# Chunked layer-norm statistics in the hidden-table pipeline of layer 0, and the short last chunk

A Trainium2 kernel in Tile, reviewed for correctness before it was run.

## The reference

~~~python
import numpy as np
import jax
import jax.numpy as jnp
def _softmax(x, axis=-1):
    return jax.nn.softmax(x, axis=axis)
def _gelu(x):
    return jax.nn.gelu(x, approximate=True)
def _silu(x):
    return jax.nn.silu(x)
def _sigmoid(x):
    return jax.nn.sigmoid(x)
def _layernorm(x, axis=-1, eps=1e-05):
    m = jnp.mean(x, axis=axis, keepdims=True)
    v = jnp.var(x, axis=axis, keepdims=True)
    return (x - m) / jnp.sqrt(v + eps)
def _scatter_add(tgt, idx, src, axis=0):
    return tgt.at[idx].add(src)
def _segment_sum(src, seg, n):
    return jax.ops.segment_sum(src, seg, n)
kernel_name = 'mk_gnn_preln_d2_gnn_r8_21e7b8'
def setup_inputs(seed: int=0):
    np.random.seed(seed)
    _w = jnp.asarray
    def _rec_inputs():
        import jax
        import jax.numpy as jnp
        _gk = jax.random.key(seed)
        x = -0.0002117 + 1 * jax.random.normal(jax.random.fold_in(_gk, 1), (12500, 256), jnp.float32)
        src = jax.random.randint(jax.random.fold_in(_gk, 2), (200000,), 0, 12500, jnp.int32)
        dst = jnp.minimum((12500 * jax.random.uniform(jax.random.fold_in(_gk, 3), (200000,)) ** 2.0).astype(jnp.int32), 99999)
        _o = jnp.argsort(dst, stable=True)
        src = src[_o]
        dst = dst[_o]
        edge_weight = jax.random.uniform(jax.random.fold_in(_gk, 13), (200000,), jnp.float32, 0.0, 1)
        edge_weight1 = jax.random.uniform(jax.random.fold_in(_gk, 14), (200000, 1), jnp.float32, 0.0, 1)
        return (x, src, dst, edge_weight, edge_weight1)
    x, src, dst, edge_weight, edge_weight1 = _rec_inputs()
    def _L0_gnn_setup():
        import jax, jax.numpy as jnp
        import numpy as np
        N_NODES = 12500
        N_EDGES = 400000
        IN_DIM = 256
        OUT_DIM = 256
        key = jax.random.key(seed)
        k1, k2, k3, k4, k5 = jax.random.split(key, 5)
        x = jax.random.normal(k1, (N_NODES, IN_DIM), dtype=jnp.float32)
        limit = np.sqrt(6.0 / (IN_DIM + OUT_DIM)).astype(np.float32)
        weight = jax.random.uniform(k2, (IN_DIM, OUT_DIM), dtype=jnp.float32, minval=-limit, maxval=limit)
        values = jax.random.uniform(k3, (N_EDGES,), dtype=jnp.float32)
        row = jnp.sort(jax.random.randint(k4, (N_EDGES,), 0, N_NODES, dtype=jnp.int32))
        col = jax.random.randint(k5, (N_EDGES,), 0, N_NODES, dtype=jnp.int32)
        return {'x': x, 'weight': weight, 'values': values, 'row': row, 'col': col}
    _L0_gnn_all = _L0_gnn_setup()
    _L0_gnn_in = {k: v for k, v in _L0_gnn_all.items() if k in ('weight',)}
    del _L0_gnn_all
    def _L1_gnn_setup():
        import jax, jax.numpy as jnp
        import numpy as np
        BS = 512
        EMBED = 256
        NHEAD = 8
        HDIM = EMBED // NHEAD
        E = BS * BS
        def _xavier(key, shape):
            lim = float(np.sqrt(6.0 / (shape[0] + shape[1])))
            return jax.random.uniform(key, shape, jnp.float32, -lim, lim)
        key = jax.random.key(seed)
        ks = jax.random.split(key, 6)
        feats = jax.random.normal(ks[0], (BS, EMBED), jnp.float32)
        dst = jnp.repeat(jnp.arange(BS), BS)
        src = jnp.tile(jnp.arange(BS), BS)
        edge_index = jnp.stack([src, dst], axis=1).astype(jnp.int32)
        edge_attr = jnp.zeros((E, 1), jnp.float32)
        return {'feats': feats, 'edge_index': edge_index, 'edge_attr': edge_attr, 'Wq': _xavier(ks[1], (EMBED, EMBED)), 'bq': jnp.zeros((EMBED,), jnp.float32), 'Wk': _xavier(ks[2], (EMBED, EMBED)), 'bk': jnp.zeros((EMBED,), jnp.float32), 'Wv': _xavier(ks[3], (EMBED, EMBED)), 'bv': jnp.zeros((EMBED,), jnp.float32), 'Wo': _xavier(ks[4], (EMBED, EMBED)), 'bo': jnp.zeros((EMBED,), jnp.float32)}
    _L1_gnn_all = _L1_gnn_setup()
    _L1_gnn_in = {k: v for k, v in _L1_gnn_all.items() if k in ('Wq', 'bq', 'Wk', 'bk', 'Wv', 'bv', 'Wo', 'bo')}
    del _L1_gnn_all
    return {'x': x, 'src': src, 'dst': dst, 'edge_weight': edge_weight, 'edge_weight1': edge_weight1, 'L0_gnn_weight': _L0_gnn_in['weight'], 'L1_gnn_Wq': _L1_gnn_in['Wq'], 'L1_gnn_bq': _L1_gnn_in['bq'], 'L1_gnn_Wk': _L1_gnn_in['Wk'], 'L1_gnn_bk': _L1_gnn_in['bk'], 'L1_gnn_Wv': _L1_gnn_in['Wv'], 'L1_gnn_bv': _L1_gnn_in['bv'], 'L1_gnn_Wo': _L1_gnn_in['Wo'], 'L1_gnn_bo': _L1_gnn_in['bo']}
def reference(x, src, dst, edge_weight, edge_weight1, L0_gnn_weight, L1_gnn_Wq, L1_gnn_bq, L1_gnn_Wk, L1_gnn_bk, L1_gnn_Wv, L1_gnn_bv, L1_gnn_Wo, L1_gnn_bo):
    import jax
    import jax.numpy as jnp
    def _L0_gnn_ref(x, weight, values, row, col):
        import jax, jax.numpy as jnp
        import numpy as np
        N_NODES = 12500
        N_EDGES = 400000
        IN_DIM = 256
        OUT_DIM = 256
        h = x @ weight
        msgs = values[:, None] * h[col]
        out = jax.ops.segment_sum(msgs, row, num_segments=N_NODES)
        return out
    def _L1_gnn_ref(feats, edge_index, edge_attr, Wq, bq, Wk, bk, Wv, bv, Wo, bo):
        import jax, jax.numpy as jnp
        import numpy as np
        BS = 512
        EMBED = 256
        NHEAD = 8
        HDIM = EMBED // NHEAD
        E = BS * BS
        def _xavier(key, shape):
            lim = float(np.sqrt(6.0 / (shape[0] + shape[1])))
            return jax.random.uniform(key, shape, jnp.float32, -lim, lim)
        bs = feats.shape[0]
        scale = 1.0 / np.sqrt(HDIM)
        q = (feats @ Wq.T + bq).reshape(bs, NHEAD, HDIM).transpose(1, 0, 2)
        k = (feats @ Wk.T + bk).reshape(bs, NHEAD, HDIM).transpose(1, 0, 2)
        v = (feats @ Wv.T + bv).reshape(bs, NHEAD, HDIM).transpose(1, 0, 2)
        r, c = (edge_index[:, 0], edge_index[:, 1])
        qe = q[:, c, :]
        ke = k[:, r, :]
        ve = v[:, r, :]
        sim = jnp.einsum('hed,hed->eh', qe, ke) * scale
        m = jax.ops.segment_max(sim, c, num_segments=bs)
        p = jnp.exp(sim - m[c])
        s = jax.ops.segment_sum(p, c, num_segments=bs)
        attn = p / s[c]
        out_e = attn.T[..., None] * ve
        out_e = out_e.transpose(1, 0, 2).reshape(-1, NHEAD * HDIM)
        agg = jax.ops.segment_sum(out_e, c, num_segments=bs)
        return agg @ Wo.T + bo
    edge_index_t = jnp.stack([src, dst], axis=1)
    h = jnp.maximum(_layernorm(x, axis=-1), 0.0)
    x = x + _L0_gnn_ref(h, L0_gnn_weight, edge_weight, src, dst)
    h = jnp.maximum(_layernorm(x, axis=-1), 0.0)
    x = x + _L1_gnn_ref(h, edge_index_t, edge_weight1, L1_gnn_Wq, L1_gnn_bq, L1_gnn_Wk, L1_gnn_bk, L1_gnn_Wv, L1_gnn_bv, L1_gnn_Wo, L1_gnn_bo)
    return x
_drawn_inputs = setup_inputs
def setup_inputs(seed=0):
    import zlib
    import numpy as np
    out = dict(_drawn_inputs(seed))
    spreads = {'L1_gnn_bq': (0.0, 2.0),
     'L1_gnn_bk': (0.0, 2.0),
     'L1_gnn_bv': (0.0, 0.316),
     'L1_gnn_bo': (0.0, 0.316)}
    factors = {'L1_gnn_Wq': 8.0, 'L1_gnn_Wk': 8.0}
    for name, (base, spread) in spreads.items():
        noise = np.random.default_rng([zlib.crc32(name.encode()), seed]).standard_normal(out[name].shape)
        drawn = base * np.exp(spread * noise) if base else spread * noise
        out[name] = jnp.asarray(drawn.astype(out[name].dtype))
    for name, factor in factors.items():
        out[name] = (out[name] * factor).astype(out[name].dtype)
    return out
~~~

## The kernel before

This version read memory that it had not written, or went out of bounds:

~~~text
RuntimeError: Attempt to read data for sbuf tensor mv4_342 (id: 75) accessed memory that's partially uninitialized
~~~

Parts that the change does not touch are left out, as marked.

~~~python
import math
from contextlib import ExitStack
import concourse.bass as bass
from concourse import mybir
from concourse.masks import make_identity
F32 = mybir.dt.float32
I32 = mybir.dt.int32
U8 = mybir.dt.uint8
I16 = mybir.dt.int16
ALU = mybir.AluOpType
AF = mybir.ActivationFunctionType
AX = mybir.AxisListType
PSUM = bass.MemoryType.PSUM
DRAM = bass.MemoryType.DRAM
N, E, D, H, DH = 12500, 200000, 256, 8, 32
P = 128
G = 512
W = G // P
NG = (E + G - 1) // G
NBLK = (NG + P - 1) // P
TAIL = E - (NG - 1) * G
NPT = 3
NS = NPT * P
NB = 8
LAG = NB + 3
PRE = 3
ZC = 20
PRE0 = 4
HC = 4
BIAS = 49152
SB = 4
SMT = ((-1, 0), (1, 1), (1, 2), (2, 2), (3, 0), (3, 0), (3, 2), (3, 2), (3, 2), (4, 0))
NQ = (N + P - 1) // P
QL, QS = 3, 3
NBT = (NG + NB - 1) // NB
NJ, CB, CJ = 98, 2, 7
NR0 = P * NJ
PL, JL = N // NJ, N % NJ
QW = 80
OL, OU = 2, 3
PACE = N ** 0.5 / NG
END = NG + LAG + 6
MA = QW + 2
NEG = -3.0e38
EPS = 1e-5
SW = 125
SCALE = float(DH) ** -0.5
def blk(g):
    return g // P, g % P
class Gnn:
    def __init__(self, tc, ins, out):
        self.tc, self.nc, self.i, self.out = tc, tc.nc, ins, out
    def consts(self, cp):
        nc = self.nc
        self.ident = cp.tile([P, P], F32, name="ident")
        make_identity(nc, self.ident)
        it = cp.tile([P, P], I32, name="it")
        nc.gpsimd.iota(it, pattern=[[1, P]], base=0, channel_multiplier=0)
        self.iof = cp.tile([P, P], F32, name="iof")
        nc.vector.tensor_copy(self.iof, it)
        ic = cp.tile([P, 1], I32, name="ic")
        nc.gpsimd.iota(ic, pattern=[[1, 1]], base=0, channel_multiplier=1)
        self.pcol = cp.tile([P, 1], F32, name="pcol")
        nc.vector.tensor_copy(self.pcol, ic)
        self.npcol = cp.tile([P, 1], F32, name="npcol")
        nc.vector.tensor_scalar(self.npcol, self.pcol, -1.0, None, op0=ALU.mult)
        self.trash = cp.tile([P, 1], F32, name="trash")
        nc.vector.tensor_scalar(self.trash, self.pcol, float(N), None, op0=ALU.add)
        self.lower = cp.tile([P, P], F32, name="lower")
        nc.vector.tensor_scalar(self.lower, self.iof, self.pcol, None, op0=ALU.is_lt)
        nb = NB * H
        self.selg = cp.tile([nb, NB], F32, name="selg")
        self.selh = cp.tile([nb, H], F32, name="selh")
# ... lines 74 to 76 left out
        self.eps = cp.tile([P, 1], F32, name="eps")
        nc.vector.memset(self.eps, EPS)
    def sort_consts(self, it, ic):
        nc, kp = self.nc, self.k0
        ev = kp.tile([P, 1], I32, name="ev")
        nc.vector.tensor_scalar(ev, ic, 1, None, op0=ALU.bitwise_and)
        self.sgn = kp.tile([P, 1], F32, name="sgn")
        nc.vector.tensor_scalar(self.sgn, ev, -2.0, 1.0, op0=ALU.mult, op1=ALU.add)
        gr = kp.tile([P, P], I32, name="gr")
        nc.vector.tensor_scalar(gr, it, 1, None, op0=ALU.logical_shift_right)
        nc.vector.tensor_tensor(gr, gr, it, op=ALU.bitwise_xor)
        self.turn = kp.tile([P, 7, P], F32, name="turn")
        for j in range(7):
            bt = kp.tile([P, P], I32, name="bt", bufs=2)
            nc.vector.tensor_scalar(bt, gr, j, 1, op0=ALU.logical_shift_right, op1=ALU.bitwise_and)
            nc.vector.tensor_scalar(self.turn[:, j], bt, -2.0, 1.0, op0=ALU.mult, op1=ALU.add)
        self.iop = self.tp.tile([P, G], F32, name="iop")[:, :P]
# ... lines 94 to 107 left out
    def cols(self, rows, ng, outs):
        nc = self.nc
        pc = self.tp.tile([P, G], F32, name="tps", bufs=2).rearrange("p (w e) -> p w e", e=P)
# ... lines 111 to 114 left out
    def prep_a(self, b):
        nc, cp, wp = self.nc, self.kp, self.wp
        ng = min(P, NG - b * P)
        si = wp.tile([P, G], I32, name="si", bufs=1)
        self.load_group_rows(si, self.i["src"], b, True)
        di = wp.tile([P, G], I32, name="di", bufs=1)
        self.load_group_rows(di, self.i["dst"], b, True)
        ei = wp.tile([P, G], F32, name="W")
        self.load_group_rows(ei, self.i["edge_weight"], b, False)
        if b < NPT:
            ki = wp.tile([P, G], I32, name="ki", bufs=1)
# ... lines 126 to 128 left out
            K = wp.tile([P, G], F32, name="K")
# ... lines 130 to 132 left out
    def prep_c(self, b):
# ... lines 134 to 136 left out
        df = self.k0.tile([P, G], F32, name=f"df{b}")
        nc.vector.tensor_copy(df, di)
        self.df[b] = df
        gb = cp.tile([P, 7], F32, name=f"gb{b}")
# ... lines 141 to 150 left out
        gi = cp.tile([P, 7], I32, name=f"gi{b}")
        nc.vector.tensor_copy(gi, gb)
        self.gb[b], self.gi[b] = gb, gi
        sf = wp.tile([P, G], F32, name="sf", bufs=1)
        nc.vector.tensor_copy(sf, si)
        ci = self.csi[b] = cp.tile([P, P, W], I32, name=f"ci{b}")
# ... lines 157 to 159 left out
        sh = wp.tile([P, G], I16, name="sh", bufs=1)
        nc.vector.tensor_copy(sh, si)
        nc.sync.dma_start(self.SR[:ng], sh[:ng])
        l0 = self.l0r = self.k0.tile([P, G], F32, name="l0r")
        nc.vector.tensor_scalar(l0, df, gb[:, 0:1], None, op0=ALU.subtract)
        self.csf, self.cl0, self.cew = [self.k0.tile([P, P, W], F32, name=f"c{k}") for k in range(3)]
# ... lines 166 to 168 left out
    def sort(self, b):
        nc, wp, tp = self.nc, self.wp, self.tp
        K, V = self.KW
        def halves(v, flip):
            return v[:, :, 0], v[:, ::-1, 1] if flip else v[:, :, 1]
        def stage(d, flip=False, kp=None, vp=None, rows=False):
# ... lines 175 to 180 left out
            if kp is None:
                kp = tp.tile([P, G], F32, name="kp", bufs=1)[:, :G // 2].rearrange("p (n m) -> p n m", m=e)
# ... lines 183 to 185 left out
            if vp is None:
                vp = tp.tile([P, G], F32, name="vp", bufs=1)
                nc.scalar.copy(vp, V)
            m = wp.tile([P, G // 2], I32, name="m").rearrange("p (n m) -> p n m", m=e)
            nc.vector.tensor_tensor(m, a, kp, op=ALU.is_gt)
            K = wp.tile([P, G], F32, name="K")
# ... lines 192 to 200 left out
        def turned(t):
            ps = tp.tile([P, G], F32, name="tps", bufs=2)
            for w in range(W):
                nc.tensor.transpose(ps[:, w * P:(w + 1) * P], t[:, w * P:(w + 1) * P], self.ident)
            return ps
        for k in range(1, 10):
            stage(1 << (k - 1), True)
            yield
            for j in range(k - 2, -1, -1):
                stage(1 << j)
                yield
        for k in range(10, 17):
            kt, vt = turned(K), turned(V)
            K = wp.tile([P, G], F32, name="K")
            nc.vector.tensor_tensor(K.rearrange("p (w e) -> p w e", e=P), kt.rearrange("p (w e) -> p w e", e=P),
                                    self.turn[:, k - 10][:, None, :].to_broadcast([P, W, P]), op=ALU.mult)
            V = wp.tile([P, G], F32, name="W")
            nc.scalar.copy(V, vt)
            for j in range(k - 10, -1, -1):
                stage(1 << j, vp=vt if j == k - 10 else None, rows=True)
                yield
            if k == 16:
                break
            kt, vt = turned(K), turned(V)
            K = wp.tile([P, G], F32, name="K")
            nc.scalar.copy(K, kt)
            V = wp.tile([P, G], F32, name="W")
            nc.scalar.copy(V, vt)
            stage(G // 2, kp=kt, vp=vt)
            yield
            for j in range(7, -1, -1):
                stage(1 << j)
                yield
        k0 = self.k0
        dT = k0.tile([P, G], I32, name=f"dT{b}")
        ki = K.bitcast(I32)
        nc.vector.tensor_scalar(dT, ki, (1 << 14) - 1, None, op0=ALU.bitwise_and)
        sp = wp.tile([P, G], I32, name="sp", bufs=1)
        nc.vector.tensor_scalar(sp, ki, 14, None, op0=ALU.logical_shift_right)
        sf = wp.tile([P, G], F32, name="spf", bufs=1)
        nc.vector.tensor_copy(sf, sp)
        eT = k0.tile([P, G], F32, name=f"eT{b}")
        nc.scalar.copy(eT, V)
        yield
        rows = turned(sf)
        bc = wp.tile([P, 1], F32, name="bc", bufs=1)
        nc.vector.tensor_reduce(bc, rows, op=ALU.min, axis=AX.X)
        nc.vector.memset(bc[0:1], float(BIAS))
        gs = k0.tile([P, 1], I32, name=f"gs{b}")
        nc.vector.tensor_scalar(gs, bc, -float(BIAS), None, op0=ALU.add)
        br = tp.tile([P, G], F32, name="tps", bufs=2)[:, :P]
        nc.tensor.transpose(br, bc.to_broadcast([P, P]), self.ident)
        bs = wp.tile([P, P], F32, name="bs", bufs=1)
        nc.scalar.copy(bs, br)
        sT = k0.tile([P, G], F32, name=f"sT{b}")
        nc.vector.tensor_tensor(sT.rearrange("p (w e) -> p w e", e=P), sf.rearrange("p (w e) -> p w e", e=P),
                                br[:, None, :].to_broadcast([P, W, P]), op=ALU.subtract)
        yield
        cs = k0.tile([P, P], F32, name=f"cs{b}")
        nc.vector.memset(cs[:, 0:1], -1.0)
        nc.vector.tensor_sub(cs[:, 1:], bs[:, 1:], bs[:, :P - 1])
        fm = wp.tile([P, 4], F32, name="fm", bufs=1)
        nc.vector.tensor_reduce(fm[:, 0:1], cs, op=ALU.max, axis=AX.X)
        nc.vector.tensor_scalar(cs, cs, self.pcol, None, op0=ALU.is_equal)
        nc.vector.tensor_reduce(fm[:, 1:2], sT, op=ALU.max, axis=AX.X)
        nc.vector.tensor_scalar(fm[:, 2:3], bs[:, P - 1:], float(N - P + BIAS), None, op0=ALU.is_lt)
        nc.vector.tensor_scalar(fm[:, 3:4], fm[:, 1:2], float(P - 1), None, op0=ALU.is_gt)
        nc.vector.tensor_scalar(fm[:, 0:1], fm[:, 0:1], float(P), None, op0=ALU.is_gt)
        nc.vector.tensor_tensor(fm[:, 2:3], fm[:, 2:3], fm[:, 3:4], op=ALU.max)
        nc.vector.tensor_tensor(self.fl[:, b, 0:1], fm[:, 0:1], fm[:, 2:3], op=ALU.max)
        self.part[b] = dT, eT, sT, gs, cs
    def layernorm_relu(self, xt, h, r=P):
        mv = self.ln_stats(xt, r)
        sd = self.ln_root(mv, r)
        self.ln_scale(sd, mv, r)
        self.ln_norm(xt, h, sd, r)
    def ln_stats(self, xt, r):
        nc, wp = self.nc, self.wp
        st = wp.tile([P, 6], F32, name="st")
        nc.vector.bn_stats(st[:r], xt[:r])
        mv = wp.tile([P, 2], F32, name="mv", bufs=5)
        nc.vector.bn_aggr(mv[:r], st[:r])
        return mv
    def ln_root(self, mv, r):
        sd = self.wp.tile([P, 2], F32, name="sd", bufs=5)
        self.nc.scalar.activation(sd[:r, 0:1], mv[:r, 1:2], AF.Sqrt, bias=self.eps[:r])
        return sd
    def ln_scale(self, sd, mv, r):
        nc = self.nc
        nc.vector.reciprocal(sd[:r, 0:1], sd[:r, 0:1])
        nc.vector.scalar_tensor_tensor(sd[:r, 1:2], mv[:r, 0:1], -1.0, sd[:r, 0:1], op0=ALU.mult, op1=ALU.mult)
    def ln_norm(self, xt, h, sd, r):
        self.nc.scalar.activation(h[:r], xt[:r], AF.Relu, bias=sd[:r, 1:2], scale=sd[:r, 0:1])
    def load_l0(self, g):
        nc, wp = self.nc, self.wp
        b, p = blk(g)
        v = nc.sync.value_load(self.gi[b][p:p + 1, 0:1], min_val=int((PACE * (g - OL - 1)) ** 2) - 2, max_val=N - P)
        hw = wp.tile([P, D], F32, name="hw")
        nc.sync.dma_start(hw, self.HW[bass.ds(v, P), :])
        sr = wp.tile([P, W, P], I16, name="sr")
        nc.sync.dma_start(sr.rearrange("p w e -> p (w e)"),
                          bass.AP(tensor=self.SR.tensor, offset=self.SR.offset + p * G, ap=[[0, P], [1, G]]))
        self.ld[g] = hw, sr
    def bank(self):
        return self.tp.tile([P, G], F32, name="pg", bufs=2)
    def group_l0(self, g):
        nc, wp = self.nc, self.wp
        p = blk(g)[1]
        hw, sr = self.ld.pop(g)
        S = wp.tile([P, W, P], F32, name="S", bufs=1)
        nc.vector.tensor_tensor(S, sr, self.csf[:, p, :, None].to_broadcast([P, W, P]), op=ALU.is_equal)
        oh = wp.tile([P, W, P], F32, name="oh0", bufs=1)
        cnt = wp.tile([P, W], F32, name="cnt", bufs=1)
        scr = wp.tile([P, P], F32, name="scr", bufs=1)
        for w in range(W):
            nc.vector.tensor_scalar(oh[:, w], self.iop, self.cl0[:, p, w:w + 1], self.cew[:, p, w:w + 1],
                                    op0=ALU.is_equal, op1=ALU.mult)
            nc.vector.scalar_tensor_tensor(scr, S[:, w], 1.0, self.lower, op0=ALU.mult, op1=ALU.mult,
                                           accum_out=cnt[:, w:w + 1])
        tr = wp.tile([P, W], F32, name="tr", bufs=1)
        nc.vector.tensor_scalar(tr, cnt, 0.0, self.trash, op0=ALU.is_gt, op1=ALU.mult)
        idx = wp.tile([P, W], I32, name="idx")
        nc.vector.tensor_tensor(idx, tr, self.csf[:, p], op=ALU.max)
        yield
        pct = self.bank().rearrange("p (w e) -> p w e", e=P)
        for w in range(W):
            nc.tensor.matmul(pct[:, w], oh[:, w], S[:, w], start=True, stop=True)
        ct = wp.tile([P, W, P], F32, name="ct", bufs=1)
        nc.scalar.copy(ct, pct)
        ms = wp.tile([P, W, D], F32, name="ms")
        for a in range(W // 2):
            pm = self.bank().rearrange("p (c d) -> p c d", d=D)
            for c in range(2):
                nc.tensor.matmul(pm[:, c], ct[:, 2 * a + c], hw, start=True, stop=True)
            nc.scalar.copy(ms[:, 2 * a:2 * a + 2], pm)
        for w in range(W):
            yield
            nc.gpsimd.indirect_dma_start(
                out=self.A[0], out_offset=bass.IndirectOffsetOnAxis(ap=idx[:, w:w + 1], axis=0),
                in_=ms[:, w], in_offset=None, compute_op=ALU.add)
    def hidden(self):
        nc, wp, tp = self.nc, self.wp, self.tp
        nt = (N + P - 1) // P
        X, Y, T, M, R = {}, {}, {}, {}, {}
        nch = (nt + HC - 1) // HC
        chunks = list(range(nch - 2, nch)) + list(range(nch - 2))
        seq = [i for c in chunks for i in range(c * HC, min(nt, (c + 1) * HC))]
        def rows(t, c):
            n = min(HC * P, N - c * HC * P) // P
            return t[c * HC * P:(c * HC + n) * P].rearrange("(k p) d -> p k d", p=P), n
        def load(c):
            X[c] = wp.tile([P, HC, D], F32, name="xh", bufs=3)
            v, n = rows(self.i["x"], c)
            nc.sync.dma_start(X[c][:, :n], v)
            if N - (c * HC + n) * P < P and n < HC:
                nc.sync.dma_start(X[c][:N % P, n], self.i["x"][N - N % P:N])
        def tile_of(i):
            return divmod(i, HC) + (min(P, N - i * P),)
        def last(i):
            return i % HC == HC - 1 or i == nt - 1
        def stats(i):
            c, j, r = tile_of(i)
            if j == 0:
                M[c] = wp.tile([P, HC, 2], F32, name="mv4")
            k = chunks.index(c) + 1
            if j == 1 and k < nch:
                load(chunks[k])
            st = wp.tile([P, 6], F32, name="st")
            nc.vector.bn_stats(st[:r], X[c][:r, j])
            nc.vector.bn_aggr(M[c][:r, j], st[:r])
            T[i] = {}
        def root(i):
            c, j, r = tile_of(i)
            if last(i):
                R[c] = wp.tile([P, HC, 2], F32, name="sd4")
                nc.scalar.activation(R[c][:, :j + 1, 0], M[c][:, :j + 1, 1], AF.Sqrt, bias=self.eps)
        def scale(i):
            c, j, r = tile_of(i)
            if last(i):
                m, a = M[c][:, :j + 1], R[c][:, :j + 1]
                nc.vector.reciprocal(a[:, :, 0], a[:, :, 0])
                nc.vector.scalar_tensor_tensor(a[:, :, 1], m[:, :, 0], -1.0, a[:, :, 0], op0=ALU.mult, op1=ALU.mult)
        def norm(i):
            c, j, r = tile_of(i)
            h = T[i]["h"] = wp.tile([P, D], F32, name="h", bufs=3)
            nc.gpsimd.tensor_scalar(h[:r], X[c][:r, j], R[c][:r, j, 0:1], R[c][:r, j, 1:2], op0=ALU.mult, op1=ALU.add)
        def turn(i):
            r = tile_of(i)[2]
            pt = T[i]["pt"] = tp.tile([P, 2, P], F32, name="pt", bufs=1)
            for k in range(2):
                nc.tensor.transpose(pt[:, k, :r], T[i]["h"][:r, k * P:(k + 1) * P], self.ident[:r, :r])
        def turned(i):
            r = tile_of(i)[2]
            ht = T[i]["ht"] = wp.tile([P, 2, P], F32, name="ht", bufs=3)
            nc.scalar.activation(ht[:, :, :r], T[i]["pt"][:, :, :r], AF.Relu)
        def mult(i):
            r = tile_of(i)[2]
            ph = T[i]["ph"] = self.bank()[:, :D]
            for k in range(2):
                nc.tensor.matmul(ph[:r], T[i]["ht"][:, k, :r], self.w0[:, k], start=(k == 0), stop=(k == 1))
        def put(i):
            c, j, r = tile_of(i)
            if j == 0:
                Y[c] = wp.tile([P, HC, D], F32, name="yh")
            nc.scalar.copy(Y[c][:r, j], T.pop(i)["ph"][:r])
            if j == HC - 1 or i == nt - 1:
                v, n = rows(self.HW, c)
                nc.sync.dma_start(v, Y[c][:, :n])
                if r < P:
                    nc.sync.dma_start(self.HW[N - r:N], Y[c][:r, n])
        load(chunks[0])
        q = HC + 1
        fs = ((turn, q + 1), (mult, q + 2), (norm, q), (scale, 1), (stats, 0), (root, 0), (turned, q + 1), (put, q + 2))
        for s in range(nt + q + 2):
            for f, k in fs:
                if 0 <= s - k < nt:
                    f(seq[s - k])
            yield
    def load_s(self, g):
        nc = self.nc
        b, p = blk(g)
        hg = self.hg[g] = self.wp.tile([P, W, D], F32, name="hg", bufs=PRE0 + 2)
        for w in range(W):
            nc.gpsimd.indirect_dma_start(out=hg[:, w], out_offset=None, in_=self.HW,
                                         in_offset=bass.IndirectOffsetOnAxis(ap=self.part[b][0][:, w * P + p:w * P + p + 1],
                                                                             axis=0))
    def onehot_s(self, g):
        b, p = blk(g)
        _, eT, sT, _, _ = self.part[b]
        oh = self.ohs[g] = self.wp.tile([P, W, P], F32, name="ohs")
        for w in range(W):
            c = slice(w * P + p, w * P + p + 1)
            self.nc.vector.tensor_scalar(oh[:, w], self.iop, sT[:, c], eT[:, c], op0=ALU.is_equal, op1=ALU.mult)
    def sum_s(self, g):
        nc = self.nc
        b, p = blk(g)
        oh, hg = self.ohs.pop(g), self.hg.pop(g)
        pg = self.pgs[g] = self.bank()[:, :D]
        for w in range(W):
            if p and w == W - 1:
                nc.tensor.matmul(pg[0:1], self.part[b][4][:, p:p + 1], self.wn[g - 1], start=False, stop=False)
            nc.tensor.matmul(pg, oh[:, w], hg[:, w], start=(w == 0), stop=(w == W - 1))
        self.wn.pop(g - 1, None)
    def window_s(self, g):
        b, p = blk(g)
        v = self.base[g] = self.nc.sync.value_load(self.part[b][3][p:p + 1, 0:1], min_val=0, max_val=N - 1)
        tw = self.tw[g] = self.wp.tile([P, D], F32, name="tw", bufs=4)
        self.nc.sync.dma_start(tw, self.A[b][bass.ds(v, P), :])
    def carry_s(self, g):
        if g % P < P - 1:
            wn = self.wn[g] = self.wp.tile([P, D], F32, name="wn")
            self.nc.scalar.copy(wn, self.pgs[g])
    def store_s(self, g):
        nc = self.nc
        ws = self.wp.tile([P, D], F32, name="ws", bufs=4)
        nc.vector.tensor_add(ws, self.pgs.pop(g), self.tw.pop(g))
        v = self.base.pop(g)
        to = ws
        if blk(g)[0] == NPT - 1:
            self.X[g] = dict(x=ws, base=v)
            to = self.wp.tile([P, D], F32, name="wb", bufs=1)
            nc.vector.tensor_add(to, ws, self.bo)
        nc.sync.dma_start(self.A[1 + blk(g)[0]][bass.ds(v, P), :], to)
    def project_s(self, t):
        nc, wp, tp, X = self.nc, self.wp, self.tp, self.X
        def turn(X):
            X["pt"] = tp.tile([P, 2, P], F32, name="pt", bufs=1)
            for k in range(2):
                nc.tensor.transpose(X["pt"][:, k], X["h"][:, k * P:(k + 1) * P], self.ident)
        def mult(X):
            X["kv"] = tp.tile([P, G], F32, name="tps", bufs=2)
            for k in range(2):
                nc.tensor.matmul(X["kv"], X["ht"][:, k], self.wkv[:, k], start=(k == 0), stop=(k == 1))
        def stats(X):
            X["mv"] = self.ln_stats(X["x"], P)
        def root(X):
            X["sd"] = self.ln_root(X["mv"], P)
        def scale(X):
            self.ln_scale(X["sd"], X["mv"], P)
        def norm(X):
            X["h"] = wp.tile([P, D], F32, name="h", bufs=3)
            self.ln_norm(X["x"], X["h"], X["sd"], P)
        def turned(X):
            X["ht"] = wp.tile([P, 2, P], F32, name="ht", bufs=3)
            nc.scalar.copy(X["ht"], X["pt"])
            nc.sync.dma_start(self.HT[:, :, bass.ds(X["base"], P)], X["ht"])
        def put(X):
            kv = wp.tile([P, G], F32, name="K")
            nc.vector.tensor_add(kv, X["kv"], self.bias.rearrange("p a d -> p (a d)"))
            nc.sync.dma_start(self.KV[bass.ds(X["base"], P), :], kv)
        for f, k in ((turn, 3), (mult, 4), (stats, 0), (root, 0), (scale, 1), (norm, 2), (turned, 3), (put, 4)):
            if t - 1 - k in X:
                f(X[t - 1 - k])
        X.pop(t - 5, None)
    def init_table(self, k, eng):
        nc = self.nc
        tv = self.A[k][:N].rearrange("n d -> (n d)").rearrange("(p f) -> p f", p=P)
        xv = self.i["x"].rearrange("n d -> (n d)").rearrange("(p f) -> p f", p=P)
        n = N * D // P // ZC
        for j in range(ZC):
            s = slice(j * n, (j + 1) * n)
            yield lambda s=s: eng.dma_start(tv[:, s], xv[:, s])
    def zero_agg(self, z, eng):
        w = D + H
        q, m = divmod(N + P, P)
        nz = z.shape[1] // w
        av = self.AG[:P * q].rearrange("(p j) d -> p (j d)", p=P)
        for j in range(0, q, nz):
            n = min(nz, q - j)
            yield lambda j=j, n=n: eng.dma_start(av[:, j * w:(j + n) * w], z[:, :n * w])
        yield lambda: eng.dma_start(self.AG[P * q:], z[:m, :w])
    def prep_b(self):
        nc, cp, wp = self.nc, self.kp, self.wp
        self.wt = {}
        for n in ("q", "k", "v", "o"):
            raw = wp.tile([P, 2, D], F32, name="wraw", bufs=1)
            nc.sync.dma_start(raw, self.i["L1_gnn_W" + n].rearrange("(a p) i -> p a i", p=P))
            pw = self.bank().rearrange("p (c d) -> p c d", d=D)
            for k in range(2):
                for a in range(2):
                    nc.tensor.transpose(pw[:, k, a * P:(a + 1) * P], raw[:, a, k * P:(k + 1) * P], self.ident)
            self.wt[n] = pw
            if n in "kv":
                if n == "k":
                    self.wkv = self.wk.tile([P, 2, 2 * D], F32, name="wkv", bufs=1)
                o = self.wkv[:, :, (n == "v") * D:(n == "v") * D + D]
            else:
                t = cp.tile([P, 2, D], F32, name="wt" + n, bufs=1)
# ... lines 529 to 531 left out
        self.bias = self.wk.tile([P, 2, D], F32, name="bias", bufs=1)
        self.bo = cp.tile([P, D], F32, name="bo")
        self.bq = cp.tile([P, D], F32, name="bq")
# ... lines 535 to 539 left out
    def project(self):
        nc, wp, tp = self.nc, self.wp, self.tp
        for i in range(NQ):
            r = min(P, N - i * P)
            x = wp.tile([P, D], F32, name="x1")
            nc.sync.dma_start(x[:r], self.A[NPT][i * P:i * P + r])
            h = wp.tile([P, D], F32, name="h")
            self.layernorm_relu(x, h, r)
            xb = wp.tile([P, D], F32, name="xb")
            nc.vector.tensor_add(xb[:r], x[:r], self.bo[:r])
            nc.sync.dma_start(self.A[NPT][i * P:i * P + r], xb[:r])
            pt = tp.tile([P, 2, P], F32, name="pt", bufs=2)
            for k in range(2):
                nc.tensor.transpose(pt[:, k, :r], h[:r, k * P:(k + 1) * P], self.ident[:r, :r])
            ht = wp.tile([P, 2, P], F32, name="ht")
            nc.scalar.copy(ht[:, :, :r], pt[:, :, :r])
            nc.sync.dma_start(self.HT[:, :, i * P:i * P + r], ht[:, :, :r])
            pkv = tp.tile([P, 2 * D], F32, name="pkv", bufs=2)
            for k in range(2):
                nc.tensor.matmul(pkv[:r], ht[:, k, :r], self.wkv[:, k], start=(k == 0), stop=(k == 1))
            kv = wp.tile([P, 2 * D], F32, name="kvo")
            nc.vector.tensor_add(kv[:r], pkv[:r], self.bias[:r].rearrange("p a d -> p (a d)"))
            nc.sync.dma_start(self.KV[i * P:i * P + r], kv[:r])
    def query_load(self, i):
        r = min(P, N - i * P)
        t = self.qh[i] = self.wp.tile([P, 2, P], F32, name="qh")
        self.nc.sync.dma_start(t[:, :, :r], self.HT[:, :, i * P:i * P + r])
    def query_mult(self, i):
        r = min(P, N - i * P)
        t, ps = self.qh.pop(i), self.tp.tile([P, 2, D], F32, name="pq", bufs=3)[:r, 0]
# ... lines 570 to 572 left out
    def query_put(self, i):
        r = min(P, N - i * P)
        o = self.wp.tile([P, D], F32, name="qo", bufs=1)
        self.nc.vector.tensor_add(o[:r], self.qp.pop(i), self.bq[:r])
        self.nc.sync.dma_start(self.Q[i * P:i * P + r], o[:r])
    def out_load(self, i):
        nc, wp = self.nc, self.wp
        r = min(P, N - i * P)
        a = wp.tile([P, D + H], F32, name="oa", bufs=1)
        nc.sync.dma_start(a[:r], self.AG[i * P:i * P + r])
        x = wp.tile([P, D], F32, name="ox", bufs=2)
        nc.sync.dma_start(x[:r], self.A[NPT][i * P:i * P + r])
        self.ot[i] = dict(a=a, x=x)
    def out_norm(self, i):
        T, r = self.ot[i], min(P, N - i * P)
        T["an"] = self.wp.tile([P, D], F32, name="an", bufs=1)
        self.normed(T["a"], T["an"], r)
    def normed(self, a, an, r):
        nc, wp = self.nc, self.wp
        s = wp.tile([P, H], F32, name="os", bufs=2)
# ... lines 593 to 596 left out
    def out_turn(self, i):
        T, r = self.ot[i], min(P, N - i * P)
        T["at"] = self.wp.tile([P, 2, P], F32, name="at", bufs=1)
        self.normed_cols(T["an"], T["at"], r)
    def normed_cols(self, an, at, r):
        nc = self.nc
        pt = self.tp.tile([P, 2, D], F32, name="pq", bufs=3)[:, 0].rearrange("p (k e) -> p k e", k=2)
# ... lines 604 to 609 left out
    def out_add(self, i):
        T, r = self.ot[i], min(P, N - i * P)
        T["o"] = self.wp.tile([P, D], F32, name="o", bufs=1)
        self.nc.vector.tensor_add(T["o"][:r], T["po"], T["x"][:r])
    def mixed(self, at, r):
        po = self.tp.tile([P, 2, D], F32, name="pq", bufs=3)[:r, 0]
# ... lines 616 to 638 left out
    def prep_s(self, b):
# ... lines 640 to 643 left out
        pi = wp.tile([P, G], I32, name="pi", bufs=1)
        self.load_prev_rows(pi, self.i["dst"], b)
        pf = wp.tile([P, G], F32, name="pf", bufs=1)
        nc.vector.tensor_copy(pf, pi)
        sl = wp.tile([P, G], F32, name="sl", bufs=1)
        nc.vector.tensor_scalar(sl, df, base, None, op0=ALU.subtract)
        bad = wp.tile([P, G], F32, name="bad", bufs=1)
        nc.vector.tensor_scalar(bad, sl, float(QW - 1), None, op0=ALU.is_gt)
        nc.vector.tensor_scalar(sl, sl, 0.0, 255.0, op0=ALU.max, op1=ALU.min)
        su = wp.tile([P, G], U8, name="su", bufs=1)
        nc.vector.tensor_copy(su, sl)
        nc.sync.dma_start(self.SL[b * P:b * P + ng], su[:ng])
        top = wp.tile([P, 1], F32, name="top")
        nc.vector.tensor_sub(top, last, base)
        ne = wp.tile([P, 1], F32, name="ne")
        nc.vector.tensor_scalar(ne, top, 0.0, None, op0=ALU.not_equal)
        t = wp.tile([P, G], F32, name="t", bufs=1)
        nc.vector.tensor_scalar(t, sl, 0.0, float(QW), op0=ALU.is_equal, op1=ALU.mult)
        isl = wp.tile([P, G], F32, name="isl", bufs=1)
# ... lines 663 to 666 left out
        self.nsl[b] = self.kp.tile([P, P, W], F32, name=f"nsl{b}")
        self.cols(sl, ng, [self.nsl[b]])
        mk = wp.tile([P, G + 4], F32, name="mk", bufs=1)
# ... lines 670 to 677 left out
        late = wp.tile([P, 2], F32, name="late")
# ... lines 679 to 689 left out
    def load_l1(self, g):
# ... lines 691 to 693 left out
        if i == 0:
            ns = min(SB, NG - g)
            sl = wp.tile([QW, SB, G], U8, name="slt")
# ... lines 697 to 700 left out
        qt = wp.tile([QW, D], F32, name="qt", bufs=PRE + 2)
# ... lines 702 to 706 left out
        kv = wp.tile([P, W, 2 * D], F32, name="kvt", bufs=LAG + PRE + 1)
# ... lines 708 to 711 left out
    def onehot_t(self, g):
        nc = self.nc
        oht = self.wp.tile([QW, W, P], F32, name="oht")
# ... lines 715 to 718 left out
    def onehot(self, g):
        nc = self.nc
        b, p = blk(g)
        oh = self.wp.tile([P, W, MA], F32, name="oh")
# ... lines 723 to 726 left out
    def similarity(self, g):
# ... lines 728 to 731 left out
        if i == 0:
            self.sim[g // NB] = wp.tile([P, W, NB, H], F32, name="sim")
        sim = self.sim[g // NB]
        pr = wp.tile([P, W, D], F32, name="pr", bufs=1)
        for a in range(2):
            pq = tp.tile([P, 2, D], F32, name="pq", bufs=3)
# ... lines 738 to 741 left out
    def softmax_steps(self, k):
        nc, wp, tp = self.nc, self.wp, self.tp
        nb = min(NB, NG - k * NB)
        R = nb * H
        T = {}
        def masks():
            mk = T["mk"] = wp.tile([NB * H, G + 4], F32, name="mkt", bufs=1)
            nc.sync.dma_start(mk[:R], bass.AP(tensor=self.MK.tensor, offset=self.MK.offset + k * NB * (G + 4),
                                              ap=[[G + 4, nb], [0, H], [1, G + 4]]))
        def to_rows():
            sim = self.sim.pop(k)
            ps = T["ps"] = tp.tile([P, G], F32, name="ps", bufs=1)
            for w in range(W):
                nc.tensor.transpose(ps[:R, w * P:(w + 1) * P], sim[:, w, :nb].rearrange("p g h -> p (g h)"), self.ident)
        def fwd():
            f = T["f"] = wp.tile([NB * H, G], F32, name="f", bufs=1)
            nc.vector.tensor_tensor_scan(f[:R], T["mk"][:R, :G], T["ps"][:R], NEG, op0=ALU.add, op1=ALU.max)
        def bwd():
            m = T["m"] = wp.tile([NB * H, G], F32, name="m", bufs=1)
            nc.vector.tensor_tensor_scan(m[:R, ::-1], T["mk"][:R, 1:G + 1][:, ::-1], T["f"][:R, ::-1], NEG,
                                         op0=ALU.add, op1=ALU.max)
        def sub():
            nc.vector.tensor_sub(T["f"][:R], T["ps"][:R], T["m"][:R])
            w = T["w"] = wp.tile([NB * H, NB, 2], F32, name="pmw", bufs=2)
            nc.vector.tensor_tensor(w[:R], self.selg[:R, :, None].to_broadcast([R, NB, 2]),
                                    T["m"][:R, None, ::G - 1].to_broadcast([R, NB, 2]), op=ALU.mult)
        def exp():
            e = T["e"] = wp.tile([NB * H, G], F32, name="e", bufs=1)
            nc.scalar.activation(e[:R], T["f"][:R], AF.Exp, scale=SCALE)
        def ends():
            pe = T["pe"] = tp.tile([P, G], F32, name="ps", bufs=1)[:H, :NB * 2]
# ... lines 773 to 775 left out
        def to_cols():
            pp = T["pp"] = tp.tile([P, W, NB, H], F32, name="pp", bufs=2)
# ... lines 778 to 780 left out
        def evac():
            pb = wp.tile([P, W, NB, H], F32, name="pb")
# ... lines 783 to 785 left out
    def sums(self, g):
        pv = self.pv[g] = self.wp.tile([P, W, D + H], F32, name="pv", bufs=2)
# ... lines 788 to 793 left out
    def aggregate(self, g):
        nc, wp, tp = self.nc, self.wp, self.tp
        oh, pv = self.oh.pop(g), self.pv.pop(g)
        pg = tp.tile([P, D + H], F32, name="pg", bufs=2)[:MA]
# ... lines 798 to 803 left out
    def store_agg(self, g):
        nc = self.nc
        i = g % SB
        if i == 0:
            self.ag = self.wp.tile([MA, SB, D + H], F32, name="ag")
# ... lines 809 to 871 left out
    def merge_steps(self):
        nc, wp, tp = self.nc, self.wp, self.tp
        NR = 2 * NG
        KB = (NR + P - 1) // P
        R0 = NR - (KB - 1) * P
        pd = self.PD
        T = {}
        def big(n, *shape):
            t = wp.tile([P, W * 2 * D], F32, name="kvt", bufs=LAG + PRE + 1)[:, :n]
# ... lines 881 to 887 left out
        def loads():
            b = big(2 * KB * P)
            pdr, S = b[:, :KB * P], b[:, KB * P:].rearrange("p (k e) -> p k e", k=KB)
            pdc = wp.tile([P, KB], F32, name="pdc", bufs=1)
# ... lines 892 to 897 left out
        def same():
            pdr, S, pdc = T["pdr"], T["S"], T["pdc"]
            cnt = wp.tile([P, KB], F32, name="cntm", bufs=1)
            tr = wp.tile([P, KB], F32, name="trm", bufs=1)
            scr = wp.tile([P, P], F32, name="scrm", bufs=1)
            T["idx"] = wp.tile([P, KB], I32, name="idxm", bufs=1)
            T["nid"] = wp.tile([P, KB], I32, name="nidm", bufs=1)
# ... lines 905 to 936 left out
        def factor_cols():
            pf = T["pf"] = tp.tile([P, G], F32, name="ps", bufs=1)[:, :KB * H].rearrange("p (k h) -> p k h", h=H)
            fc = T["fc"] = wp.tile([P, KB, H], F32, name="fc", bufs=1)
# ... lines 940 to 954 left out
        def total(k):
            r, rt, fc = size(k), T["rt"], T["fc"]
            sc = wp.tile([P, D + H], F32, name="scm", bufs=2)
# ... lines 958 to 961 left out
            pg = tp.tile([P, G], F32, name="ps", bufs=1)[:, :D + H]
# ... lines 963 to 994 left out
    def output(self):
        nc, wp, tp = self.nc, self.wp, self.tp
        X, AN, O, AT = {}, {}, {}, {}
        def head(i):
            c, j = divmod(i, CJ)
            if j == 0:
                a = wp.tile([P, CJ, D + H], F32, name="ac")
                nc.sync.dma_start(a, self.rows(self.AG, c, CJ))
                X[c] = wp.tile([P, CJ, D], F32, name="xc")
                nc.scalar.dma_start(X[c], self.rows(self.A[NPT], c, CJ))
                s = wp.tile([P, CJ, H], F32, name="s")
                nc.vector.tensor_scalar(s, a[:, :, D:], 1e-30, None, op0=ALU.max)
                nc.vector.reciprocal(s, s)
                AN[c] = wp.tile([P, CJ, D], F32, name="an")
# ... lines 1009 to 1011 left out
                O[c] = wp.tile([P, CJ, D], F32, name="o")
            pt = tp.tile([P, 2, P], F32, name="ptc", bufs=2)
            for k in range(2):
                nc.tensor.transpose(pt[:, k], AN[c][:, j, k * P:(k + 1) * P], self.ident)
            at = AT[i] = wp.tile([P, 2, P], F32, name="at")
            nc.scalar.copy(at, pt)
        def tail(i):
            c, j = divmod(i, CJ)
            at = AT.pop(i)
            po = tp.tile([P, D], F32, name="poc", bufs=3)
# ... lines 1022 to 1042 left out
    def flags(self):
        nc, wp = self.nc, self.wp
        r = wp.tile([P, 2], F32, name="flr")
        nc.vector.tensor_reduce(r, self.fl.rearrange("p b c -> p c b"), op=ALU.max, axis=AX.X)
        pt = self.tp.tile([P, 2, P], F32, name="pt", bufs=1)[:2, 0]
        nc.tensor.transpose(pt, r, self.ident)
        m = wp.tile([2, 1], F32, name="flm")
        nc.vector.tensor_reduce(m, pt, op=ALU.max, axis=AX.X)
        self.fi = self.kp.tile([2, 1], I32, name="fi")
# ... lines 1052 to 1054 left out
    def edge_cols(self, i, names):
        nc, wp = self.nc, self.wp
        out = []
        for n, v, dt in names:
            t = wp.tile([SW, 1], dt, name="e" + n, bufs=1)
# ... lines 1060 to 1062 left out
    def gather(self, name, tab, idx, width):
        t = self.wp.tile([SW, width], F32, name=name, bufs=1)
# ... lines 1065 to 1067 left out
    def row_of(self, col):
        pt = self.tp.tile([SW, SW], F32, name="prow", bufs=1)
        self.nc.tensor.transpose(pt, col.to_broadcast([SW, SW]), self.ident[:SW, :SW])
        return pt
    def same(self, idx):
        nc, wp = self.nc, self.wp
        f = wp.tile([SW, 1], F32, name="sff", bufs=1)
        nc.vector.tensor_copy(f, idx)
        S = wp.tile([SW, SW], F32, name="sS", bufs=1)
        nc.vector.tensor_scalar(S, self.row_of(f), f, None, op0=ALU.is_equal)
        scr = wp.tile([SW, SW], F32, name="sscr", bufs=1)
        cnt = wp.tile([SW, 1], F32, name="scnt", bufs=1)
        nc.vector.scalar_tensor_tensor(scr, S, 1.0, self.lower[:SW, :SW], op0=ALU.mult, op1=ALU.mult, accum_out=cnt)
        nc.vector.tensor_scalar(cnt, cnt, 0.0, self.trash[:SW], op0=ALU.is_gt, op1=ALU.mult)
        first = wp.tile([SW, 1], I32, name="sfirst", bufs=1)
        nc.vector.tensor_tensor(first, cnt, f, op=ALU.max)
        return S, first
    def add_rows(self, tab, S, first, val, width):
        nc = self.nc
        ps = self.tp.tile([SW, width], F32, name="padd", bufs=1)
        nc.tensor.matmul(ps, S, val, start=True, stop=True)
        t = self.wp.tile([SW, width], F32, name="sadd", bufs=1)
# ... lines 1090 to 1092 left out
    def rest_l0(self):
        tc, nc, I = self.tc, self.nc, self.i
        with tc.tile_pool(name="ws", bufs=1) as self.wp, \
                tc.tile_pool(name="ps", bufs=1, space=PSUM) as self.tp:
# ... lines 1097 to 1104 left out
    def rest_l1(self):
        tc, nc, I = self.tc, self.nc, self.i
        with tc.tile_pool(name="ws", bufs=1) as self.wp, \
                tc.tile_pool(name="ps", bufs=1, space=PSUM) as self.tp:
            wp = self.wp
            zz = wp.tile([P, 4 * (D + H)], F32, name="zag")
# ... lines 1111 to 1113 left out
            z = wp.tile([P, (N + P + P - 1) // P * H], F32, name="zm")
# ... lines 1115 to 1118 left out
            with tc.For_i(0, E // SW, 1) as i:
# ... lines 1120 to 1124 left out
                sim = wp.tile([SW, H], F32, name="ssim")
# ... lines 1126 to 1129 left out
                new = wp.tile([SW, H], F32, name="snew")
                for hh in range(H):
                    t = wp.tile([SW, SW], F32, name="smx")
# ... lines 1133 to 1137 left out
            with tc.For_i(0, E // SW, 1) as i:
# ... lines 1139 to 1141 left out
                sim = wp.tile([SW, H], F32, name="ssim")
                nc.sync.dma_start(sim, self.SS[bass.ds(i * SW, SW), :])
                nc.vector.tensor_sub(sim, sim, m)
                pv = wp.tile([SW, D + H], F32, name="spv")
# ... lines 1146 to 1151 left out
    def layer0(self):
        tc, nc = self.tc, self.nc
        ET = mybir.EngineType
        with tc.tile_pool(name="k0", bufs=1) as self.k0, tc.tile_pool(name="w0", bufs=2) as self.wp, \
                tc.tile_pool(name="p0", bufs=1, space=PSUM) as self.tp:
            self.z = self.k0.tile([P, N * D // P // ZC], F32, name="z")
# ... lines 1158 to 1160 left out
            self.w0 = self.k0.tile([P, 2, D], F32, name="w0")
# ... lines 1162 to 1250 left out
    def run(self, hook=lambda k, n: None):
        tc, nc = self.tc, self.nc
        SP = mybir.EngineType.SP
        self.df, self.gb, self.gi, self.csi, self.nsl = {}, {}, {}, {}, {}
        with ExitStack() as es:
            cp = es.enter_context(tc.tile_pool(name="c", bufs=1))
            self.dp = es.enter_context(tc.tile_pool(name="dram", bufs=1, space=DRAM))
            self.kp = cp
            self.KV = self.dp.tile([N + P, 2 * D], F32, name="KV")
            self.Q = self.dp.tile([N + P, D], F32, name="Q")
            self.HT = self.dp.tile([P, 2, N + P], F32, name="HT")
            self.SR = self.dp.tile([NG - NS, G], I16, name="SR")
            self.HW = self.dp.tile([N, D], F32, name="HW")
            self.SL = self.dp.tile([NG, G], U8, name="SL")
            self.MK = self.dp.tile([NG, G + 4], F32, name="MK")
            self.PD = self.dp.tile([NBLK * 2 * P], F32, name="PD")
            self.PR = self.dp.tile([2 * NG, D + H], F32, name="PR")
            self.MT = self.dp.tile([N + P, H], F32, name="MT")
            self.SS = self.dp.tile([E, H], F32, name="SS")
            self.AG = self.dp.tile([N + P, D + H], F32, name="AG")
            self.fl = cp.tile([P, NBLK, 2], F32, name="fl")
            self.pm = cp.tile([H, NBT * NB * 2], F32, name="pm")
            self.A = [self.dp.tile([N + P, D], F32, name=f"acc{k}") for k in range(NPT + 1)]
            with tc.tile_pool(name="wk", bufs=1) as self.wk:
                self.layer0()
                hook(self, "l0")
                with tc.If(self.flag(0) > 0):
                    self.rest_l0()
                    with tc.tile_pool(name="wB", bufs=2) as self.wp, \
                            tc.tile_pool(name="pB", bufs=1, space=PSUM) as self.tp:
                        self.project()
            hook(self, "b")
            with tc.tile_pool(name="w1", bufs=2) as self.wp, tc.tile_pool(name="p1", bufs=1, space=PSUM) as self.tp:
# ... lines 1284 to 1287 left out
            with tc.If(self.flag(1) > 0):
                self.rest_l1()
                hook(self, "m")
                with tc.tile_pool(name="w3", bufs=3) as self.wp, tc.tile_pool(name="p3", bufs=1, space=PSUM) as self.tp:
# ... lines 1292 to 1296 left out
_INS = ['x', 'src', 'dst', 'edge_weight', 'edge_weight1', 'L0_gnn_weight', 'L1_gnn_Wq', 'L1_gnn_bq', 'L1_gnn_Wk',
        'L1_gnn_bk', 'L1_gnn_Wv', 'L1_gnn_bv', 'L1_gnn_Wo', 'L1_gnn_bo']
def kernel(**inputs):
# ... lines 1300 to 1305 left out
    for name in _INS:
        a = np.ascontiguousarray(inputs[name])
        arrays["in_" + name] = a
        args[name] = nc.dram_tensor("in_" + name, a.shape, mybir.dt.from_np(a.dtype), kind="ExternalInput").ap()
    args["out"] = nc.dram_tensor("out_0", (N, D), F32, kind="ExternalOutput").ap()
# ... lines 1311 to 1315 left out
~~~

## The change

The pipeline in `hidden` normalises the node features four tiles at a time. Each tile's mean and variance go into a shared `mv4` tile, and one Sqrt activation, one reciprocal and one multiply then serve the whole chunk on all 128 partitions. The node count is not a multiple of 128, so the last tile of the last chunk fills only part of its column. The change presets that chunk's statistics tile to 1.0, so that the full-height batched operations have defined input on the rows that hold no node.

~~~diff
--- before.py
+++ after.py
@@ -361,8 +361,10 @@
         def stats(i):
             c, j, r = tile_of(i)
             if j == 0:
                 M[c] = wp.tile([P, HC, 2], F32, name="mv4")
+                if nt - c * HC <= HC:
+                    nc.vector.memset(M[c], 1.0)
             k = chunks.index(c) + 1
             if j == 1 and k < nch:
                 load(chunks[k])
             st = wp.tile([P, 6], F32, name="st")
~~~

## The check

The check is the build for the chip, then a run in the instruction-level simulator with its race detector on. The run must end, and the outputs must be finite and agree with the reference within bounds. The ways it can end:

A. it passes
B. a data race: two accesses to the same memory (SBUF, PSUM or DRAM) that nothing orders, a PSUM bank conflict among them
C. a semaphore race: a wait that different increments can meet, or an increment or clear that is not ordered with a wait and can change what the wait sees
D. deadlock or hang: instructions wait on each other for ever, whether the build finds the cycle, the simulator stops, or the run times out
E. NaN or inf turns up in an output or on the way
F. wrong values: finite, but they differ from the reference by more than the check allows
G. a read of memory that was never written or still holds another tile's data, or an access out of bounds
H. the build refuses the kernel: no space, an operand or instruction that the hardware rules do not allow, or a check of the builder such as low-precision accumulation
I. the chip stops the program with an error

## The review, before the run

**Does the memset cover the read that failed?** `nt` = 98, `HC` = 4 and `nch` = 25. The last tile, 97, has r = 12500 − 97·128 = 84 rows.
- In chunk 24, `bn_aggr(M[c][:r, j], ...)` leaves partitions 84–127 of column 1 unwritten. `root` reads `M[c][:, :j + 1, 1]` on all partitions, which matches the reported error on `mv4`.
- `nt - c * HC <= HC` gives 2 <= 4 for c = 24 and 6 <= 4 for c = 23. Only chunk 24 is preset, and it is the only chunk with a short tile.
- The memset covers the whole `[P, HC, 2]` tile. The second full-height read, `m[:, :, 0]` in `scale`, is therefore covered too.

**Order of the memset.** It is traced at j == 0, before either `bn_aggr` of the chunk. It overlaps both on the same engine, so Tile keeps the write order and real statistics land on top. It cannot erase tile 96, because it runs once per chunk.

**Values on the padding rows.** The results are sqrt(1 + 1e-5), its reciprocal, and −1 times that, all finite. `norm` uses only `R[c][:r, j, ...]`, so none of these reach a result.

**`sd4`.** `root` writes column 0 and `scale` writes column 1, both at full height for `:j + 1`. `norm` reads only these.

**Rest of the short tile.**
- `X[c][:N % P, n]` with n = 1 loads the 84 rows.
- `h[:r]`, `pt[:, k, :r]`, `ht[:, :, :r]`, `ph[:r]` and `Y[c][:r, j]` all stop at r.
- The stores are `Y[c][:, :1]` to rows 12288–12415 and `Y[c][:r, n]` to the last 84 rows. No unwritten byte is read and the two ranges are disjoint.

**Pipeline timing.** The sequence is chunk 23 (positions 0–3), chunk 24 (4–5), chunk 0 (6–9), and so on.
- `scale` for chunk 24 runs at step 6, and its norms at steps 9 and 10.
- `mv4`, two slots: M[0] takes M[23]'s slot at step 6, after its last use at step 4. M[1] takes M[24]'s slot at step 10, after step 6.
- `sd4`, two slots: R[0] comes at step 9 and R[23] ends at step 8. R[1] comes at step 13 and R[24] ends at step 10.
- `xh`, three slots: X[1] is requested at step 7, while `norm(95)` still reads X[23] at step 8. The load must wait, but that norm depends on nothing from X[1] and on nothing queued behind its load, so there is no cycle. The previous version was built with the same tiles.
- `h` (3), `ht` (3), `pt` (1) and `pg` (2) have a producer and consumer at most one step apart.

**PSUM.** The change adds no PSUM access. `mult` opens one two-step accumulation group per `bank()` tile, with `start=(k == 0)`, and `put` reads it after the stop.

**HW ordering.** `load_l0` declares a lower bound of 11866 for group 384, and chunk 23 starts at row 11776. The two chunks computed first therefore cover every row these dynamic reads may touch. The expected first destination there is about 12080, so the bound has slack.

**Numerics.** x·rstd − mean·rstd in fp32, with Relu after the transpose, equals the reference's normalise and Relu. The change does not alter rows 0–83.

**Least trusted place.** The earlier run stopped inside `hidden`, so that error gives no evidence about execution beyond it. Windows such as `self.A[b][bass.ds(v, P), :]` reach rows past N, while `init_table` fills only `[:N]`. Any preset of those rows would lie in parts not shown. A second unwritten read, NaN or wrong value there is the main remaining risk. Nothing in the visible code points to one.

Chances: A 0.68, B 0.05, C 0.01, D 0.03, E 0.04, F 0.08, G 0.08, H 0.02, I 0.01.

Forecast: A.

## The result

The version passed the check. It also gave the right result on a Trainium2 chip.

## Why

**What the pair of runs decides.** The version before stopped in the simulator with `sbuf tensor mv4_342 (id: 75) accessed memory that's partially uninitialized`. The version after differs by two lines in `stats` and passes, so those lines removed the cause of the refusal. The message names the tensor and not the instruction.

The code leaves one chunk to blame. Tile 97 has 12500 − 97·128 = 84 rows. `nc.vector.bn_aggr(M[c][:r, j], st[:r])` therefore leaves partitions 84 to 127 of column 1 of chunk 24 unwritten. The first reader in dependency order is the Sqrt in `root`, over `M[c][:, :j + 1, 1]` on all partitions. The multiply in `scale` would be the second, through `m[:, :, 0]`.

**Coverage.** `if nt - c * HC <= HC:` is 2 <= 4 for chunk 24 and 6 <= 4 for chunk 23, so only the chunk with the short tile is preset. `nc.vector.memset(M[c], 1.0)` fills both the mean and the variance columns, which serves both readers. A preset of the variances alone would have moved the refusal from `root` to `scale`. With `<` in place of `<=` this shape would behave the same, but a tile count divisible by `HC` with a short last tile would lose its preset. Neither variant was run.

**Order of the writes.** The memset sits under `if j == 0:`, and `seq` visits tile 96 before tile 97. Both `bn_aggr` writes come later in the code and overlap the memset, so Tile's tracking of overlapping writes keeps them on top of it. Placed at j == 1, the memset would have erased the statistics of tile 96 and given finite wrong rows (not run).

**Values.** The padding rows become sqrt(1 + 1e-5), its reciprocal, and minus that. All are finite. A preset of −1.0 would have asked for the root of a negative number (not run). Of these values `norm` reads only `R[c][:r, j, 0:1]` and `R[c][:r, j, 1:2]`, so no padding row reaches a result, and rows 0 to 83 are computed as before.

**Slots.** The memset is now the first write of chunk 24's tile, at step 4 of the loop `for s in range(nt + q + 2):`. `mv4` has two slots. Chunk 0's first write at step 6 comes after chunk 23's last read, `scale` at step 4. Chunk 1's first write at step 10 comes after chunk 24's last read at step 6. No write of an `mv4` tile has to wait for a reader that comes later in the code.

**The rest of the short tile.** `pt[:, k, :r]`, `ht[:, :, :r]`, `ph[:r]` and `Y[c][:r, j]` all stop at 84 rows. The full-height store uses `Y[c][:, :n]` with n = 1, and the short rows go out through `Y[c][:r, n]`. Had the first store covered two tiles, its slice of `HW` would have run past row N (not run).

**What is not settled.** The earlier run ended at the refused read, so it gave no evidence about what executes after it. The passing run supplies that evidence for the code that these inputs execute (the bodies under `tc.If` run only if a flag is set), but it does not say which line protects each place. The accumulator windows that can reach past row N, `self.A[b][bass.ds(v, P), :]`, passed without the printed code showing what fills those rows. No run shows which outputs, if any, the old version would have got wrong on a chip; by the code the unwritten rows are cut off in `norm`.

## On a chip

The Trainium skill's "ScalarE: Activation LUTs" page says that the engine evaluates table splines and that sqrt is generated to a loose error budget. For this version the chip run gave the right result, so the Sqrt used here was accurate enough for these inputs. What the old version's unwritten rows of `mv4` would have held on a chip rests on nothing shown.

## The review in hindsight

The forecast was right. The step that decided it was matching the error to one tile and one chunk: 84 rows in tile 97, a full-height read in `root`, and the preset condition evaluated as 2 <= 4 for chunk 24 and 6 <= 4 for chunk 23. It then checked the second full-height read, `m[:, :, 0]`, where a narrower preset would have failed next.

Two further steps closed the matter: the memset runs before tile 96's statistics and so cannot erase them, and the padding values stay finite and stop at `:r` in `norm`.

One reason reaches the right conclusion but names more than it needs. "It overlaps both on the same engine, so Tile keeps the write order" also mentions the shared engine. The order rests on Tile tracking overlapping writes to the tile, and would hold with the memset on another engine.

The place named as least trusted, the windows past row N, did not fail.

## What to carry to other kernels

When several partial tiles are gathered into one tile so that a single full-height instruction can serve them, list every full-height read and check that each byte it touches has a writer in the chunk with the short tile. A preset of the whole tile belongs before the first real write of that chunk. Any preset must cover every byte that a batched reader takes and no other write fills, and needs a value that stays finite through the whole chain. Then check that the consumers still cut at the true row count, so that the preset never reaches a result.
